# A change to a kernel

A Trainium2 kernel in raw Bass. Each change is traced through the code before it is run; then its result is given, and at the end why.

## The inputs

The reference program's inputs, by name, type and shape:

~~~text
L0_attn_x: float32 [4, 1024, 128]
L0_attn_conv_w: float32 [3, 128]
L0_attn_W_bc: float32 [128, 32]
L0_attn_b_bc: float32 [32]
L0_attn_W_dt: float32 [128, 8]
L0_attn_b_dt: float32 [8]
L0_attn_W_dtp: float32 [8, 128]
L0_attn_b_dtp: float32 [128]
L0_attn_A_log: float32 [128, 16]
L0_attn_Dcoeff: float32 [128]
L0_ffn_w_gate: float32 [352, 128]
L0_ffn_w_up: float32 [352, 128]
L0_ffn_w_down: float32 [128, 352]
~~~

## The kernel

This version passes the check below.

~~~python
import concourse.bass as bass
from concourse import mybir
from contextlib import ExitStack
fp32 = mybir.dt.float32
bf16 = mybir.dt.bfloat16
u16 = mybir.dt.uint16
ALU = mybir.AluOpType
ACT = mybir.ActivationFunctionType
AX = mybir.AxisListType
BATCH, LENGTH, D = 4, 1024, 128
N = 16
RANK = 8
INNER = 352
UNIT = 512
UNITS = BATCH * LENGTH // UNIT
TILES = UNIT // 128
E = 128 // N
GROUPS = D // E
QUAD = 32
QUADS = D // QUAD
PARTS = 3
STACK = PARTS * QUAD
BLOCK = 16
CHUNKS = [(0, 128), (128, 128), (256, 96)]
EPS = 1e-5
GROUP_OF = [(k % QUADS) * (GROUPS // QUADS) + k // QUADS for k in range(GROUPS)]
RESTACKS = PARTS * QUADS
DB = 4
PRODUCTS = 8
ODD_STATES = 4
EXPONENT, MAGIC = 0x7F80, 1.5 * 2.0 ** 22
TIE_DOWN = 1.0 - 2.0 ** -23
DVE_PREP, DVE_GATE, DVE_QUANT, DVE_DOWN = 1, 10, 6, 2
ACT_PREP = 1
POOL_NORM = 1
MULTIPLES = (2, 4, 6, 8, 10, 16, 2 * GROUPS, 2 * (2 + 4), 2 * DVE_GATE, 32 * RESTACKS)
def blocked(t):
    return t.rearrange("p (b k) -> p b k", k=BLOCK)
def spread_out(t):
    return t.rearrange("p (b a) -> p b a", a=1).broadcast_to([t.shape[0], t.shape[1], BLOCK])
FIRST_PAIR = 1
class Unit:
    def __init__(self, first, pair=None, multiples=None):
        self.first, self.pair, self.multiples = first, pair, multiples
    def at(self, each, more=0):
        if self.pair is None:
            return self.first * each + more
        return self.multiples[2 * each] + (self.first * each + more)
    def nth(self, each, more=0):
        if self.pair is None:
            return self.first // 2 * each + more
        return self.multiples[each] + (self.first // 2 * each + more)
    def beyond(self, n):
        return self.first + (0 if self.pair is None else 2 * FIRST_PAIR) >= n
def run(engine, step, multiples):
    def units(i, *loop):
        return [Unit(i + n, *loop) if loop or 0 <= i + n < UNITS else None for n in (1, 0, -1, -2, -3)]
    for i in range(-1, 2 * FIRST_PAIR + 1):
        step(*units(i), i % 2)
    with engine.Fori(FIRST_PAIR, UNITS // 2 - 1) as pair:
        of_pair = {m: engine.snap(pair * m) for m in multiples}
        step(*units(1, pair, of_pair), 1)
        step(*units(2, pair, of_pair), 0)
    for i in range(UNITS - 1, UNITS + 3):
        step(*units(i), i % 2)
def later(s, a, k, ahead, p):
    k += ahead
    unit, k, p = (s, k, p) if k < GROUPS else (a, k - GROUPS, 1 - p)
    return (unit, k, p) if unit is not None else None
class Order:
    def __init__(self, engine, semaphore, per_unit):
        self.engine, self.semaphore, self.per_unit = engine, semaphore, per_unit
        self.counted = None
    def unit(self, u):
        self.u, self.n = u, 0
    def mark(self, instruction):
        self.n += 1
        return instruction.then_inc(self.semaphore, 1)
    def need(self):
        self.engine.wait_ge(self.semaphore, self.u.at(self.per_unit, self.n))
def wait_apart(engine, register, met, semaphore, u, each, more):
    value = u.at(each, more)
    if u.pair is not None:
        engine.reg_mov(register, value)
        value = engine.snap(register)
    engine.wait_ge(met, 1)
    engine.wait_ge(semaphore, value)
def build(nc, x, conv_w, w_bc, b_bc, w_dt, b_dt, w_dtp, b_dtp, a_log, dcoeff, w_gate, w_up, w_down, out):
    x_tiles = x.rearrange("b (h q p) d -> (b h) p q d", p=128, q=TILES)
    out_tiles = out.rearrange("b (h q p) d -> (b h) p q d", p=128, q=TILES)
    x_rows = x.rearrange("b l d -> d (b l)")
    ctx = ExitStack()
    with ctx:
        ctx.enter_context(nc.allow_non_contiguous_dma(reason="small weights by column; one row of x per unit"))
        def sb(name, shape, dt=fp32):
            return ctx.enter_context(nc.sbuf_tensor(name, shape, dt))
        def pb(name, shape):
            return ctx.enter_context(nc.psum_tensor(name, shape, fp32))
        def sem(name):
            return ctx.enter_context(nc.semaphore(name))
        ident = sb("ident", [128, 128])
        spread = sb("spread", [STACK, GROUPS // QUADS, N, E], bf16)
        member = sb("member", [128, N, E])
        member_e = sb("member_e", [128, E])
        gather = sb("gather", [128, GROUPS // QUADS, QUAD])
        wbc = sb("wbc", [128, 2 * N])
        wbc_rep = sb("wbc_rep", [128, 2, N, E])
        bbc_rep = sb("bbc_rep", [128, 2])
        wdt_t = sb("wdt_t", [RANK, D])
        bdt = sb("bdt", [RANK, 1])
        wdtp = sb("wdtp", [RANK, D])
        bdtp = sb("bdtp", [D, 1])
        wz = sb("wz", [D, D])
        bz = sb("bz", [D, 1])
        alog = sb("alog", [128, GROUPS])
        aexp = sb("aexp", [128, GROUPS])
        aneg = sb("aneg", [128, GROUPS])
        taps = sb("taps", [128, 3])
        dskip = sb("dskip", [128, 1])
        dskip1 = sb("dskip1", [128, 1])
        tap_diag = sb("tap_diag", [128, 3, 128])
        skip_diag = sb("skip_diag", [128, 128])
        half = sb("half", [128, TILES])
        WCOLS = 2 * 3 * D + INNER
        gate_t = sb("gate_t", [128, INNER])
        up_t = sb("up_t", [128, INNER])
        down_t = sb("down_t", [128, 3, D])
        x_tok = [sb(f"x_tok{h}", [128, TILES, D]) for h in range(2)]
        x_feat = [sb(f"x_feat{h}", [128, UNIT + 2]) for h in range(2)]
        tanh_c = sb("tanh_c", [128, UNIT])
        u_feat = sb("u_feat", [128, UNIT])
        z_log = sb("z_log", [128, UNIT])
        z_relu = sb("z_relu", [128, UNIT])
        dtx = sb("dtx", [128, 2, UNIT])
        rest = sb("rest", [128, 2, UNIT])
        parts = sb("parts", [128, PARTS, 2, UNIT], bf16)
        stack = [sb(f"stack{h}", [STACK, QUADS, 2, UNIT], bf16) for h in range(2)]
        b_rep = [sb(f"b_rep{h}", [128, UNIT]) for h in range(2)]
        c_rep = [sb(f"c_rep{h}", [128, UNIT]) for h in range(2)]
        db = [sb(f"db{j}", [128, UNIT]) for j in range(DB)]
        states = [sb("states0", [128, GROUPS, UNIT]), sb("states1", [128, ODD_STATES, UNIT])]
        product = sb("product", [128, PRODUCTS, UNIT])
        r_feat = sb("r_feat", [128, UNIT])
        norm_bufs = [(sb(f"stats{n}", [128, TILES, 6]), sb(f"moments{n}", [128, TILES, 2]),
                      sb(f"var_eps{n}", [128, TILES]), sb(f"mean_neg{n}", [128, TILES]),
                      sb(f"rstd{n}", [128, TILES]), sb(f"shift{n}", [128, TILES])) for n in range(2)]
        x1 = [sb(f"x1_{h}", [128, TILES, D]) for h in range(2)]
        xq = sb("xq", [128, TILES, D])
        xq_t = sb("xq_t", [128, UNIT])
        gate_tanh = sb("gate_tanh", [128, 2, INNER])
        hidden = sb("hidden", [128, TILES, INNER])
        up = sb("up", [128, TILES, INNER])
        hq = sb("hq", [128, TILES, INNER])
        hq_t = sb("hq_t", [128, 3, UNIT])
        res2 = sb("res2", [128, TILES, D])
        y_all = sb("y_all", [128, UNITS, TILES * D])
        class Quant:
            def __init__(self, name, width):
                blocks = width // BLOCK
                self.amax, self.scale, self.recip, self.inv = (
                    sb(f"{name}_{what}", [128, blocks]) for what in ("amax", "scale", "recip", "inv"))
                self.norm, self.sum = (sb(f"{name}_{what}", [128, width]) for what in ("norm", "sum"))
                self.magic = sb(f"{name}_magic", [128, width], bf16)
        qx = Quant("qx", TILES * D)
        qh = Quant("qh", TILES * INNER)
        def flat(t):
            return t.rearrange("p q d -> p (q d)")
        wraw, wquant = flat(hidden[:])[:, 0:WCOLS], flat(hq[:])[:, 0:WCOLS]
        ps_decay = [pb(f"ps_decay{j}", [128, UNIT]) for j in range(2)]
        ps_dtx = [pb(f"ps_dtx{j}", [128, UNIT]) for j in range(2)]
        ps_y = pb("ps_y", [128, UNIT])
        ps_prep = pb("ps_prep", [128, UNIT])
        ps_f1 = pb("ps_f1", [128, 512])
        ps_f2 = pb("ps_f2", [128, 512])
        ps_gate = (ps_f1, ps_prep)
        vec_in = sem("vec_in")
        w_in = sem("w_in")
        masks = sem("masks")
        small = sem("small")
        decay_in = sem("decay_in")
        selectors = sem("selectors")
        z_weights = sem("z_weights")
        setup_order = sem("setup_order")
        wq_ready = sem("wq_ready")
        wt_ready = sem("wt_ready")
        wt_taken = sem("wt_taken")
        x_in = [sem(f"x_in{h}") for h in range(2)]
        halo_in = [sem(f"halo_in{h}") for h in range(2)]
        prep_mm = sem("prep_mm")
        prep_evac = sem("prep_evac")
        tanh_done = sem("tanh_done")
        u_done = sem("u_done")
        z_order = sem("z_order")
        z_evac = sem("z_evac")
        log_done = sem("log_done")
        prep_order = sem("prep_order")
        dtx_done = sem("dtx_done")
        part_done = sem("part_done")
        rest_done = sem("rest_done")
        low_part_done = sem("low_part_done")
        stacked = sem("stacked")
        dt_rep = sem("dt_rep")
        dtx_rep = sem("dtx_rep")
        decay_done = sem("decay_done")
        db_done = sem("db_done")
        scan_done = sem("scan_done")
        product_done = sem("product_done")
        sum_done = sem("sum_done")
        res_done = sem("res_done")
        gate_order = sem("gate_order")
        gate_mm = sem("gate_mm")
        var_done = [sem(f"var_done{n}") for n in range(2)]
        norm_order = [sem(f"norm_order{n}") for n in range(2)]
        shift_done = [sem(f"shift_done{n}") for n in range(2)]
        x1_done = sem("x1_done")
        x_code_done = sem("x_code_done")
        xq_done = sem("xq_done")
        xq_evac = sem("xq_evac")
        tanh_g_done = sem("tanh_g_done")
        silu_done = sem("silu_done")
        up_evac = sem("up_evac")
        hidden_done = sem("hidden_done")
        quant_order = sem("quant_order")
        h_inv_done = sem("h_inv_done")
        h_norm_done = sem("h_norm_done")
        h_code_done = sem("h_code_done")
        hq_done = sem("hq_done")
        down_mm = sem("down_mm")
        hq_evac = sem("hq_evac")
        down_order = sem("down_order")
        res2_done = sem("res2_done")
        y_done = sem("y_done")
        stored = sem("stored")
        block = ctx.enter_context(nc.Block())
        @block.sync
        def _(sp):
            def load(a, o):
                unit = sp.snap(a.at(1))
                if a.beyond(2):
                    sp.wait_ge(prep_mm, a.at(5, -2 * 5 + 1))
                sp.dma_start(x_tok[o][:], x_tiles[bass.ds(unit, 1)].rearrange("a p q d -> (a p) q d"))\
                  .then_inc(x_in[o], 16)
            def load_halo(a, o):
                row = sp.snap(a.at(UNIT, -1 if o else UNIT))
                if a.beyond(2):
                    sp.wait_ge(sum_done, a.at(GROUPS // QUADS, 1 - 2 * GROUPS // QUADS))
                halo = x_feat[1][:, 0:1] if o else x_feat[0][:, UNIT + 1:UNIT + 2]
                sp.dma_start(halo, x_rows[:, bass.ds(row, 1)]).then_inc(halo_in[o], 16)
            load(Unit(0), 0)
            for dst, src in (
                (taps[:], conv_w.rearrange("k d -> d k")), (wdt_t[:], w_dt.rearrange("d r -> r d")), (wdtp[:], w_dtp),
                (bdt[:], b_dt.rearrange("(p a) -> p a", a=1)),
                (bdtp[:], b_dtp.rearrange("(p a) -> p a", a=1)),
                (wbc[:], w_bc),
                (dskip[:], dcoeff.rearrange("(p a) -> p a", a=1)),
            ):
                sp.dma_start(dst, src).then_inc(vec_in, 16)
            for j, (start, rows) in enumerate(CHUNKS):
                for i, w in enumerate((w_gate, w_up)):
                    sp.dma_start(wraw[0:rows, (i * 3 + j) * D:(i * 3 + j + 1) * D],
                                 w[start:start + rows, :]).then_inc(w_in, 16)
            sp.dma_start(wraw[:, 6 * D:6 * D + INNER], w_down).then_inc(w_in, 16)
            def restack(a, o):
                for c in range(PARTS):
                    if c < 2:
                        sp.wait_ge(part_done, a.at(2, c + 1))
                    else:
                        sp.wait_ge(low_part_done, a.at(1, 1))
                    for q in range(QUADS):
                        sp.dma_start(stack[o][c * QUAD:(c + 1) * QUAD, q, :, :],
                                     parts[q * QUAD:(q + 1) * QUAD, c, :, :]).then_inc(stacked, 16)
            def step(a, s, f, g, h, p):
                if a is not None:
                    if a.beyond(1):
                        load(a, 1 - p)
                    load_halo(a, 1 - p)
                    restack(a, 1 - p)
                if h is not None:
                    unit = sp.snap(h.at(1))
                    sp.wait_ge(y_done, h.at(1, 1))
                    sp.dma_start(out_tiles[bass.ds(unit, 1)].rearrange("a p q d -> (a p) q d"),
                                 y_all[:, bass.ds(unit, 1), :].rearrange("p a (q d) -> p (a q) d", d=D))\
                      .then_inc(stored, 16)
            run(sp, step, (2, 4, 2 * (GROUPS // QUADS), 10, 16, 2 * UNIT))
            sp.wait_ge(stored, 16 * UNITS)
        @block.scalar
        def _(act):
            a_view = a_log.rearrange("(g e) n -> e n g", e=E)
            b_view = b_bc.rearrange("(k n) -> n k", k=2)
            for e in range(E):
                act.dma_start(alog[e:128:E, :], a_view[e]).then_inc(decay_in, 16)
                act.dma_start(bbc_rep[e:128:E, :], b_view).then_inc(decay_in, 16)
            order = Order(act, z_order, ACT_PREP)
            counted = act.alloc_register("act_counted")
            def decay(s, k):
                act.wait_ge(dt_rep, s.at(GROUPS, k + 1))
                g = GROUP_OF[k]
                nc.scalar.activation(ps_decay[k % 2][:], ps_decay[k % 2][:], ACT.Exp,
                                     scale=aneg[:, g:g + 1]).then_inc(decay_done, 1)
            def setup_decay():
                act.wait_ge(decay_in, 16 * 2 * E)
                act.wait_ge(vec_in, 16 * 7)
                nc.scalar.activation(aexp[:], alog[:], ACT.Exp).then_inc(small, 1)
                act.wait_ge(small, 1)
                nc.scalar.activation(aneg[:], aexp[:], ACT.Copy, scale=-1.0).then_inc(small, 1)
                act.wait_ge(z_weights, 1)
                nc.scalar.activation(wz[:], ps_f1[:, 0:D], ACT.Copy).then_inc(small, 1)
                nc.scalar.activation(bz[:], ps_f1[:, D:D + 1], ACT.Identity, bias=bdtp[:]).then_inc(small, 1)
                act.wait_ge(small, 4)
            def setup_weights(slot):
                if slot == 13:
                    act.wait_ge(wt_ready, 1)
                    nc.scalar.activation(gate_t[:], ps_f1[:, 0:INNER], ACT.Copy).then_inc(wt_taken, 1)
                    act.wait_ge(wt_ready, 2)
                    nc.scalar.activation(up_t[:], ps_f2[:, 0:INNER], ACT.Copy).then_inc(wt_taken, 1)
                if slot == 15:
                    act.wait_ge(wt_ready, 3)
                    for j, (_, rows) in enumerate(CHUNKS):
                        nc.scalar.activation(down_t[0:rows, j, :], ps_f1[0:rows, j * D:(j + 1) * D],
                                             ACT.Copy).then_inc(wt_taken, 1)
            def prep(a, o, slot):
                if slot == 0:
                    act.wait_ge(prep_mm, a.at(5, 1))
                    if a.beyond(2):
                        act.wait_ge(sum_done, a.at(GROUPS // QUADS, 1 - 2 * GROUPS // QUADS))
                    nc.scalar.activation(x_feat[o][:, 1:UNIT + 1], ps_prep[:], ACT.Copy).then_inc(prep_evac, 1)
                if slot == 3:
                    act.wait_ge(prep_mm, a.at(5, 2))
                    if a.beyond(1):
                        act.wait_ge(u_done, a.at(1))
                    nc.scalar.activation(tanh_c[:], ps_prep[:], ACT.Tanh).then_inc(tanh_done, 1)
                if slot == 5:
                    act.wait_ge(prep_mm, a.at(5, 3))
                    if a.beyond(1):
                        act.wait_ge(dtx_done, a.at(1))
                    nc.scalar.activation(z_relu[:], ps_prep[:], ACT.Relu, bias=bz[:])
                    order.unit(a)
                    order.mark(nc.scalar.activation(z_log[:], ps_prep[:], ACT.Abs, bias=bz[:]))
                    order.need()
                    nc.scalar.activation(z_log[:], z_log[:], ACT.Exp, scale=-1.0).then_inc(z_evac, 1)
                if slot == 6:
                    act.wait_ge(z_evac, a.at(1, 1))
                    nc.scalar.activation(z_log[:], z_log[:], ACT.Ln, bias=1.0).then_inc(log_done, 1)
                if slot == 8:
                    act.wait_ge(dtx_done, a.at(1, 1))
                    if a.beyond(1):
                        act.wait_ge(stacked, a.at(16 * RESTACKS))
                    nc.scalar.activation(parts[:, 0], dtx[:], ACT.Copy).then_inc(part_done, 1)
                if slot == 10:
                    act.wait_ge(rest_done, a.at(1, 1))
                    nc.scalar.activation(parts[:, 1], rest[:], ACT.Copy).then_inc(part_done, 1)
                if slot == 8:
                    act.wait_ge(prep_mm, a.at(5, 4))
                    if a.beyond(2):
                        act.wait_ge(db_done, a.at(GROUPS, -GROUPS))
                    nc.scalar.activation(b_rep[o][:], ps_prep[:], ACT.Identity,
                                         bias=bbc_rep[:, 0:1]).then_inc(prep_evac, 1)
                if slot == 10:
                    act.wait_ge(prep_mm, a.at(5, 5))
                    if a.beyond(2):
                        act.wait_ge(product_done, a.at(GROUPS, -GROUPS))
                    nc.scalar.activation(c_rep[o][:], ps_prep[:], ACT.Identity,
                                         bias=bbc_rep[:, 1:2]).then_inc(prep_evac, 1)
            def gate(f, o, slot):
                if slot == 2:
                    act.wait_ge(sum_done, f.at(GROUPS // QUADS, GROUPS // QUADS))
                    nc.scalar.activation(r_feat[:], ps_y[:], ACT.Copy).then_inc(res_done, 1)
                if slot == 6:
                    act.wait_ge(shift_done[0], f.at(1, 1))
                    if f.beyond(2):
                        act.wait_ge(res2_done, f.at(1, -1))
                    for i in range(TILES):
                        last = nc.scalar.activation(x1[o][:, i, :], ps_f1[:, i * D:(i + 1) * D], ACT.Identity,
                                                    scale=norm_bufs[0][4][:, i:i + 1],
                                                    bias=norm_bufs[0][5][:, i:i + 1])
                    last.then_inc(x1_done, 1)
                if slot == 10:
                    act.wait_ge(gate_mm, f.at(2 + TILES, 2))
                    nc.scalar.activation(xq_t[:], ps_f1[:], ACT.Copy).then_inc(xq_evac, 1)
                if 11 <= slot < 15:
                    i = slot - 11
                    act.wait_ge(gate_mm, f.at(2 + TILES, 3 + i))
                    if f.beyond(1) or i >= 2:
                        act.wait_ge(silu_done, f.at(TILES, i - 1))
                    nc.scalar.activation(gate_tanh[:, i % 2, :], ps_gate[i % 2][:, 0:INNER], ACT.Tanh,
                                         scale=0.5).then_inc(tanh_g_done, 1)
                    if i == 0 and f.beyond(1):
                        act.wait_ge(hidden_done, f.at(TILES))
                    nc.scalar.activation(up[:, i, :], ps_f2[:, 0:INNER], ACT.Copy).then_inc(up_evac, 1)
            def down(h, slot):
                if slot in (1, 2):
                    for j in ((0, 1) if slot == 1 else (2,)):
                        rows = CHUNKS[j][1]
                        act.wait_ge(down_mm, h.at(4, 1 + j))
                        nc.scalar.activation(hq_t[0:rows, j, :], (ps_f2 if j == 1 else ps_f1)[0:rows, :],
                                             ACT.Copy).then_inc(hq_evac, 1)
                if slot == 15:
                    wait_apart(act, counted, decay_done, shift_done[1], h, 1, 1)
                    for i in range(TILES):
                        last = nc.scalar.activation(
                            y_all[:, bass.ds(h.at(1), 1), i * D:(i + 1) * D].rearrange("p a d -> p (a d)"),
                            res2[:, i, :], ACT.Identity,
                            scale=norm_bufs[1][4][:, i:i + 1], bias=norm_bufs[1][5][:, i:i + 1])
                    last.then_inc(y_done, 1)
            def step(a, s, f, g, h, p):
                for k in range(GROUPS):
                    if k == 2 and a is not None and not a.beyond(1):
                        setup_decay()
                    at = later(s, a, k, 1, p)
                    if at:
                        decay(*at[:2])
                    if s is not None:
                        if not s.beyond(1):
                            setup_weights(k)
                    if h is not None:
                        down(h, k)
                    if f is not None:
                        gate(f, 1 - p, k)
                    if a is not None:
                        prep(a, 1 - p, k)
            run(act, step, MULTIPLES)
        @block.gpsimd
        def _(pool):
            nc.gpsimd.memset(ident[:], 0.0).then_inc(masks, 1)
            nc.gpsimd.memset(spread[:], 0.0).then_inc(masks, 1)
            nc.gpsimd.memset(member[:], 0.0).then_inc(masks, 1)
            nc.gpsimd.memset(half[:], -0.5).then_inc(masks, 1)
            pool.wait_ge(masks, 4)
            nc.gpsimd.affine_select(out=ident[:], in_=ident[:], compare_op=ALU.not_equal, fill=1.0, base=0,
                                    pattern=[[-1, 128]], channel_multiplier=1).then_inc(masks, 1)
            nc.gpsimd.affine_select(out=member[:], in_=member[:], compare_op=ALU.not_equal, fill=1.0, base=0,
                                    pattern=[[-E, N], [-1, E]], channel_multiplier=1).then_inc(masks, 1)
            for c in range(PARTS):
                pool.wait_ge(masks, 6 + c)
                nc.gpsimd.affine_select(out=spread[:], in_=spread[:], compare_op=ALU.not_equal, fill=1.0,
                                        base=-QUAD * c, pattern=[[-E, GROUPS // QUADS], [0, N], [-1, E]],
                                        channel_multiplier=1).then_inc(masks, 1)
            orders = [Order(pool, norm_order[n], POOL_NORM) for n in range(2)]
            def times_c(s, k, p):
                pool.wait_ge(scan_done, s.at(GROUPS, k + 1))
                if k == 0:
                    pool.wait_ge(prep_evac, s.at(3, 3))
                if k % QUADS == 0 and (s.beyond(1) or k >= PRODUCTS):
                    pool.wait_ge(sum_done, s.at(GROUPS // QUADS, (k - PRODUCTS) // QUADS + 1))
                state = states[p][:, k % states[p].shape[1], :]
                nc.gpsimd.tensor_tensor(product[:, k % PRODUCTS, :], state, c_rep[p][:],
                                        ALU.mult).then_inc(product_done, 1)
            def norm(u, n):
                _, _, var_eps, mean_neg, rstd, shift = norm_bufs[n]
                pool.wait_ge(var_done[n], u.at(1, 1))
                orders[n].unit(u)
                orders[n].mark(nc.gpsimd.tensor_tensor(rstd[:], var_eps[:], half[:], ALU.pow))
                orders[n].need()
                nc.gpsimd.tensor_tensor(shift[:], mean_neg[:], rstd[:], ALU.mult).then_inc(shift_done[n], 1)
            def prep(a, slot):
                if slot == 11:
                    pool.wait_ge(part_done, a.at(2, 2))
                    if a.beyond(1):
                        pool.wait_ge(stacked, a.at(16 * RESTACKS))
                    nc.gpsimd.tensor_tensor(parts[:, 2], rest[:], parts[:, 1], ALU.subtract)\
                      .then_inc(low_part_done, 1)
            def gate(f, slot):
                if slot == 4:
                    norm(f, 0)
                if slot == 9:
                    pool.wait_ge(x_code_done, f.at(1, 1))
                    if f.beyond(1):
                        pool.wait_ge(gate_mm, f.at(2 + TILES, 2 - 2 - TILES))
                    nc.gpsimd.tensor_tensor(blocked(flat(xq[:])), blocked(qx.norm[:]),
                                            spread_out(qx.scale[:]), ALU.mult).then_inc(xq_done, 1)
            def times_up(f, i):
                pool.wait_ge(silu_done, f.at(TILES, i + 1))
                pool.wait_ge(up_evac, f.at(TILES, i + 1))
                nc.gpsimd.tensor_tensor(hidden[:, i, :], hidden[:, i, :], up[:, i, :], ALU.mult).then_inc(hidden_done, 1)
            def quant(g, slot):
                if slot == 6:
                    pool.wait_ge(h_inv_done, g.at(1, 1))
                    nc.gpsimd.tensor_tensor(blocked(qh.norm[:]), blocked(flat(hidden[:])),
                                            spread_out(qh.inv[:]), ALU.mult).then_inc(h_norm_done, 1)
                if slot == 13:
                    pool.wait_ge(h_code_done, g.at(1, 1))
                    if g.beyond(1):
                        pool.wait_ge(down_mm, g.at(4, -1))
                    nc.gpsimd.tensor_tensor(blocked(flat(hq[:])), blocked(qh.norm[:]),
                                            spread_out(qh.scale[:]), ALU.mult).then_inc(hq_done, 1)
            def step(a, s, f, g, h, p):
                for k in range(GROUPS):
                    if s is not None:
                        times_c(s, k, p)
                    if h is not None and k == 5:
                        norm(h, 1)
                    if g is not None:
                        quant(g, k)
                    if k == 0 and g is not None:
                        times_up(g, 3)
                    if f is not None:
                        gate(f, k)
                    if k >= 13 and f is not None:
                        times_up(f, k - 13)
                    if a is not None:
                        prep(a, k)
            run(pool, step, MULTIPLES)
        @block.vector
        def _(dve):
            setup = Order(dve, setup_order, 0)
            order_p = Order(dve, prep_order, DVE_PREP)
            order_g = Order(dve, gate_order, DVE_GATE)
            order_q = Order(dve, quant_order, DVE_QUANT)
            order_d = Order(dve, down_order, DVE_DOWN)
            counted = dve.alloc_register("dve_counted")
            setup.unit(Unit(0))
            setup.mark(nc.vector.memset(wraw[96:128, 2 * D:3 * D], 0.0))
            setup.mark(nc.vector.memset(wraw[96:128, 5 * D:6 * D], 0.0))
            setup.mark(nc.vector.memset(x_feat[0][:, 0:1], 0.0))
            setup.mark(nc.vector.memset(x_feat[1][:, UNIT + 1:UNIT + 2], 0.0))
            setup.mark(nc.vector.memset(gather[:], 0.0))
            dve.wait_ge(masks, 6)
            dve.wait_ge(vec_in, 16 * 7)
            for i in range(3):
                nc.vector.tensor_scalar(tap_diag[:, i], ident[:], taps[:, i:i + 1], 0.5, ALU.mult, ALU.mult)
            for i in range(2):
                nc.vector.tensor_copy(
                    wbc_rep[:, i], wbc[:, i * N:(i + 1) * N].rearrange("p (n a) -> p n a", a=1)
                    .broadcast_to([128, N, E]))
            setup.mark(nc.vector.tensor_scalar(dskip1[:], dskip[:], 1.0, None, ALU.add))
            setup.mark(nc.vector.tensor_reduce(out=member_e[:], in_=member[:].rearrange("p n e -> p e n"),
                                               axis=AX.X, op=ALU.add))
            setup.need()
            for j in range(GROUPS // QUADS):
                nc.vector.tensor_copy(gather[:, j, j * E:(j + 1) * E], member_e[:])
            nc.vector.tensor_scalar(skip_diag[:], ident[:], dskip1[:], None, ALU.mult).then_inc(selectors, 1)
            def quant_op(n, src, dst, b, order, width, twice=1.0):
                blocks = width // BLOCK
                magic, norm = b.magic[:, 0:width], b.norm[:, 0:width]
                if n == 0:
                    return nc.vector.tensor_reduce(out=b.amax[:, 0:blocks], in_=blocked(src), axis=AX.X,
                                                   op=ALU.max, apply_absolute_value=True)
                if n == 1:
                    return nc.vector.tensor_scalar(b.scale[:, 0:blocks], b.amax[:, 0:blocks], 1.0 / (6.0 * twice),
                                                   1e-12, ALU.mult, ALU.max)
                if n == 2:
                    return nc.vector.reciprocal(b.recip[:, 0:blocks], b.scale[:, 0:blocks])
                if n == 3:
                    return nc.vector.tensor_scalar(b.inv[:, 0:blocks], b.recip[:, 0:blocks], TIE_DOWN / twice,
                                                   None, ALU.mult)
                if n == 4:
                    return nc.vector.tensor_tensor(blocked(norm), blocked(src), spread_out(b.inv[:, 0:blocks]),
                                                   ALU.mult)
                if n == 5:
                    high = norm.bitcast(u16).rearrange("p (w two) -> p w two", two=2)[:, :, 1]
                    return nc.vector.tensor_scalar(magic.bitcast(u16), high, EXPONENT, None, ALU.bitwise_and)
                if n == 6:
                    return nc.vector.tensor_scalar(magic, magic, 1.0, MAGIC, ALU.max, ALU.mult)
                if n == 7:
                    return nc.vector.tensor_tensor(b.sum[:, 0:width], norm, magic, ALU.add)
                if n == 8:
                    return nc.vector.tensor_tensor(norm, b.sum[:, 0:width], magic, ALU.subtract)
                return nc.vector.tensor_tensor(blocked(dst), blocked(norm), spread_out(b.scale[:, 0:blocks]),
                                               ALU.mult)
            def setup_weights(slot):
                if 1 <= slot <= 10:
                    if slot == 1:
                        dve.wait_ge(w_in, 16 * 7)
                    n = slot - 1
                    setup.need()
                    last = quant_op(n, wraw, wquant, qh, setup, WCOLS)
                    if n < 9:
                        setup.mark(last)
                    else:
                        last.then_inc(wq_ready, 1)
            def times_b(s, k, p):
                if k == 0:
                    dve.wait_ge(prep_evac, s.at(3, 2))
                dve.wait_ge(dtx_rep, s.at(GROUPS, k + 1))
                if s.beyond(1) or k >= DB:
                    dve.wait_ge(scan_done, s.at(GROUPS, k - DB + 1))
                nc.vector.tensor_tensor(db[k % DB][:], ps_dtx[k % 2][:], b_rep[p][:], ALU.mult).then_inc(db_done, 1)
            def scan(s, k, p):
                if p == 1 and k >= ODD_STATES:
                    dve.wait_ge(product_done, s.at(GROUPS, k - ODD_STATES + 1))
                elif s.beyond(2):
                    dve.wait_ge(product_done, s.at(GROUPS, k - 2 * GROUPS + (GROUPS if p else 0) + 1))
                dve.wait_ge(decay_done, s.at(GROUPS, k + 1))
                dve.wait_ge(db_done, s.at(GROUPS, k + 1))
                nc.vector.tensor_tensor_scan(
                    out=states[p][:, k % states[p].shape[1], :], data0=ps_decay[k % 2][:], data1=db[k % DB][:],
                    initial=states[0][:, k, UNIT - 1:UNIT] if p else 0.0,
                    op0=ALU.mult, op1=ALU.add).then_inc(scan_done, 1)
            def prep(a, o, slot):
                if slot == 3:
                    dve.wait_ge(tanh_done, a.at(1, 1))
                    if a.beyond(1):
                        dve.wait_ge(prep_mm, a.at(5))
                    nc.vector.scalar_tensor_tensor(
                        out=u_feat[:], in0=tanh_c[:], scalar=1.0, in1=ps_prep[:],
                        op0=ALU.add, op1=ALU.mult).then_inc(u_done, 1)
                if slot == 7:
                    order_p.need()
                    assert order_p.n == DVE_PREP
                    nc.vector.tensor_tensor(dtx[:, 1, :], dtx[:, 0, :], x_feat[o][:, 1:UNIT + 1],
                                            ALU.mult).then_inc(dtx_done, 1)
                if slot == 9:
                    dve.wait_ge(part_done, a.at(2, 1))
                    if a.beyond(1):
                        dve.wait_ge(low_part_done, a.at(1))
                    nc.vector.tensor_tensor(rest[:], dtx[:], parts[:, 0], ALU.subtract).then_inc(rest_done, 1)
            def dt(a):
                dve.wait_ge(log_done, a.at(1, 1))
                if a.beyond(1):
                    dve.wait_ge(part_done, a.at(2))
                order_p.unit(a)
                order_p.mark(nc.vector.tensor_tensor(dtx[:, 0, :], z_relu[:], z_log[:], ALU.add))
            def moments_of(n, order, src, first):
                stats, moments, var_eps, mean_neg, _, _ = norm_bufs[n]
                if first:
                    for i in range(TILES):
                        last = nc.vector.bn_stats(stats[:, i, :], src[:, i, :])
                    return order.mark(last)
                wait_apart(dve, counted, selectors, order.semaphore, order.u, order.per_unit, order.n)
                for i in range(TILES):
                    last = nc.vector.bn_aggr(moments[:, i, :], stats[:, i, :])
                order.mark(last)
                order.need()
                nc.vector.tensor_scalar(mean_neg[:], moments[:, :, 0], -1.0, None, ALU.mult)
                return nc.vector.tensor_scalar(var_eps[:], moments[:, :, 1], EPS, None, ALU.add)\
                         .then_inc(var_done[n], 1)
            def gate(f, o, slot, early):
                tok = ps_f1[:, :].rearrange("p (q d) -> p q d", q=TILES)
                src = flat(x1[o][:])
                places = {(6, False): (0,), (7, True): (1,), (7, False): (2, 3), (8, True): (4,),
                          (8, False): (5, 6), (9, True): (7,), (9, False): (8,)}
                if (slot, early) == (4, True):
                    order_g.unit(f)
                    dve.wait_ge(gate_mm, f.at(2 + TILES, 1))
                    moments_of(0, order_g, tok, True)
                if (slot, early) == (4, False):
                    moments_of(0, order_g, tok, False)
                for n in places.get((slot, early), ()):
                    if n == 0:
                        dve.wait_ge(x1_done, f.at(1, 1))
                        if f.beyond(1):
                            dve.wait_ge(xq_done, f.at(1))
                    else:
                        order_g.need()
                    last = quant_op(n, src, None, qx, order_g, TILES * D)
                    if n < 8:
                        order_g.mark(last)
                    else:
                        last.then_inc(x_code_done, 1)
                        assert order_g.n == DVE_GATE, order_g.n
                if slot >= 12 and not early:
                    i = slot - 12
                    if i == 0 and f.beyond(1):
                        dve.wait_ge(h_norm_done, f.at(1))
                    dve.wait_ge(tanh_g_done, f.at(TILES, i + 1))
                    nc.vector.scalar_tensor_tensor(
                        out=hidden[:, i, :], in0=gate_tanh[:, i % 2, :], scalar=1.0, in1=ps_gate[i % 2][:, 0:INNER],
                        op0=ALU.add, op1=ALU.mult).then_inc(silu_done, 1)
            def quant(g, slot, early):
                places = {(2, False): (0,), (3, True): (1,), (3, False): (2,), (4, True): (3,),
                          (10, False): (5,), (11, True): (6,), (11, False): (7,), (12, False): (8,)}
                for n in places.get((slot, early), ()):
                    if n == 0:
                        order_q.unit(g)
                        dve.wait_ge(hidden_done, g.at(TILES, TILES))
                        if g.beyond(1):
                            dve.wait_ge(hq_done, g.at(1))
                    elif n == 5:
                        dve.wait_ge(h_norm_done, g.at(1, 1))
                    else:
                        order_q.need()
                    last = quant_op(n, flat(hidden[:]), None, qh, order_q, TILES * INNER, 2.0)
                    if n == 3:
                        last.then_inc(h_inv_done, 1)
                    elif n == 8:
                        last.then_inc(h_code_done, 1)
                        assert order_q.n == DVE_QUANT, order_q.n
                    else:
                        order_q.mark(last)
            def down(h, o, slot, early):
                if (slot, early) == (4, False):
                    dve.wait_ge(down_mm, h.at(4, 4))
                    nc.vector.tensor_tensor(flat(res2[:]), ps_f2[:], flat(x1[o][:]), ALU.add).then_inc(res2_done, 1)
                if (slot, early) == (5, True):
                    order_d.unit(h)
                    dve.wait_ge(res2_done, h.at(1, 1))
                    moments_of(1, order_d, res2, True)
                if (slot, early) == (5, False):
                    moments_of(1, order_d, res2, False)
                    assert order_d.n == DVE_DOWN, order_d.n
            def step(a, s, f, g, h, p):
                for k in range(GROUPS):
                    at = later(s, a, k, 1, p)
                    if at:
                        times_b(*at)
                    if k == 7 and a is not None:
                        dt(a)
                    for early in (True, False):
                        if not early and s is not None:
                            scan(s, k, p)
                            if not s.beyond(1):
                                setup_weights(k)
                        if h is not None:
                            down(h, 1 - p, k, early)
                        if g is not None:
                            quant(g, k, early)
                        if f is not None:
                            gate(f, 1 - p, k, early)
                    if a is not None:
                        prep(a, 1 - p, k)
            run(dve, step, MULTIPLES)
        @block.tensor
        def _(pe):
            pe.wait_ge(masks, 9)
            pe.wait_ge(selectors, 1)
            nc.tensor.matmul(ps_f1[:, 0:D], wdt_t[:], wdtp[:], start=True, stop=True)
            nc.tensor.matmul(ps_f1[:, D:D + 1], wdtp[:], bdt[:], start=True, stop=True).then_inc(z_weights, 1)
            def setup_weights(slot):
                if slot == 12:
                    pe.wait_ge(wq_ready, 1)
                    for i, bank in enumerate((ps_f1, ps_f2)):
                        for j, (start, rows) in enumerate(CHUNKS):
                            last = nc.tensor.transpose(bank[:, start:start + rows],
                                                       wquant[0:rows, (i * 3 + j) * D:(i * 3 + j + 1) * D],
                                                       ident[0:rows, 0:rows])
                        last.then_inc(wt_ready, 1)
                if slot == 14:
                    pe.wait_ge(wt_taken, 1)
                    for j, (start, rows) in enumerate(CHUNKS):
                        last = nc.tensor.transpose(ps_f1[0:rows, j * D:(j + 1) * D],
                                                   wquant[:, 6 * D + start:6 * D + start + rows], ident[:])
                    last.then_inc(wt_ready, 1)
            def decay_of(s, k, p):
                g = GROUP_OF[k]
                if k == 0:
                    pe.wait_ge(stacked, s.at(16 * RESTACKS, 16 * RESTACKS))
                if s.beyond(1) or k >= 2:
                    pe.wait_ge(scan_done, s.at(GROUPS, k - 1))
                nc.tensor.matmul(ps_decay[k % 2][:], spread[:, g % (GROUPS // QUADS)],
                                 stack[p][:, g // (GROUPS // QUADS), 0, :], start=True, stop=True).then_inc(dt_rep, 1)
            def dtx_of(s, k, p):
                g = GROUP_OF[k]
                if k == 0:
                    pe.wait_ge(stacked, s.at(16 * RESTACKS, 16 * RESTACKS))
                if s.beyond(1) or k >= 2:
                    pe.wait_ge(db_done, s.at(GROUPS, k - 1))
                nc.tensor.matmul(ps_dtx[k % 2][:], spread[:, g % (GROUPS // QUADS)],
                                 stack[p][:, g // (GROUPS // QUADS), 1, :], start=True, stop=True).then_inc(dtx_rep, 1)
            def sum_states(s, m, p):
                if m == 0 and s.beyond(1):
                    pe.wait_ge(res_done, s.at(1))
                pe.wait_ge(product_done, s.at(GROUPS, (m + 1) * QUADS))
                if m == 0:
                    for q in range(QUADS):
                        nc.tensor.matmul(ps_y[q * QUAD:(q + 1) * QUAD, :], skip_diag[:, q * QUAD:(q + 1) * QUAD],
                                         x_feat[p][:, 1:UNIT + 1], start=True, stop=False)
                for q in range(QUADS):
                    last = nc.tensor.matmul(ps_y[q * QUAD:(q + 1) * QUAD, :], gather[:, m],
                                            product[:, (m * QUADS + q) % PRODUCTS, :],
                                            start=False, stop=(m == GROUPS // QUADS - 1))
                last.then_inc(sum_done, 1)
            def prep(a, o, slot):
                if slot == 0:
                    pe.wait_ge(x_in[o], a.nth(16, 16))
                    if a.beyond(1):
                        pe.wait_ge(prep_evac, a.at(3))
                    if a.beyond(3):
                        pe.wait_ge(silu_done, a.at(TILES, -2 * TILES))
                    for i in range(TILES):
                        last = nc.tensor.transpose(ps_prep[:, i * 128:(i + 1) * 128], x_tok[o][:, i, :], ident[:])
                    last.then_inc(prep_mm, 1)
                if slot == 2:
                    pe.wait_ge(prep_evac, a.at(3, 1))
                    pe.wait_ge(halo_in[o], a.nth(16, 16))
                    for i in range(3):
                        last = nc.tensor.matmul(ps_prep[:], tap_diag[:, i], x_feat[o][:, i:i + UNIT],
                                                start=(i == 0), stop=(i == 2))
                    last.then_inc(prep_mm, 1)
                if slot == 4:
                    if not a.beyond(1):
                        pe.wait_ge(small, 4)
                    pe.wait_ge(u_done, a.at(1, 1))
                    nc.tensor.matmul(ps_prep[:], wz[:], u_feat[:], start=True, stop=True).then_inc(prep_mm, 1)
                if slot == 6:
                    pe.wait_ge(z_evac, a.at(1, 1))
                    nc.tensor.matmul(ps_prep[:], wbc_rep[:, 0], u_feat[:], start=True, stop=True).then_inc(prep_mm, 1)
                if slot == 9:
                    pe.wait_ge(prep_evac, a.at(3, 2))
                    nc.tensor.matmul(ps_prep[:], wbc_rep[:, 1], u_feat[:], start=True, stop=True).then_inc(prep_mm, 1)
            def gate(f, a, slot):
                if slot == 3:
                    pe.wait_ge(res_done, f.at(1, 1))
                    if f.beyond(2):
                        pe.wait_ge(hq_evac, f.at(3, -3))
                    elif f.beyond(1):
                        pe.wait_ge(up_evac, f.at(TILES))
                    for i in range(TILES):
                        last = nc.tensor.transpose(ps_f1[:, i * D:(i + 1) * D], r_feat[:, i * 128:(i + 1) * 128],
                                                   ident[:])
                    last.then_inc(gate_mm, 1)
                if slot == 10:
                    pe.wait_ge(x1_done, f.at(1, 1))
                    pe.wait_ge(xq_done, f.at(1, 1))
                    for i in range(TILES):
                        last = nc.tensor.transpose(ps_f1[:, i * 128:(i + 1) * 128], xq[:, i, :], ident[:])
                    last.then_inc(gate_mm, 1)
                if 11 <= slot < 15:
                    i = slot - 11
                    if i == 0:
                        pe.wait_ge(xq_evac, f.at(1, 1))
                        if f.beyond(2):
                            pe.wait_ge(res2_done, f.at(1, -1))
                        elif f.beyond(1):
                            pe.wait_ge(up_evac, f.at(TILES))
                        else:
                            pe.wait_ge(wt_taken, 5)
                    elif i == 1:
                        if a is not None:
                            pe.wait_ge(prep_evac, a.at(3, 3))
                    else:
                        pe.wait_ge(silu_done, f.at(TILES, i - 1))
                    nc.tensor.matmul(ps_gate[i % 2][:, 0:INNER], xq_t[:, i * 128:(i + 1) * 128], gate_t[:],
                                     start=True, stop=True)
                    if i:
                        pe.wait_ge(up_evac, f.at(TILES, i))
                    nc.tensor.matmul(ps_f2[:, 0:INNER], xq_t[:, i * 128:(i + 1) * 128], up_t[:],
                                     start=True, stop=True).then_inc(gate_mm, 1)
            def down(h, g, slot):
                if slot in (1, 2):
                    if slot == 1:
                        pe.wait_ge(hq_done, h.at(1, 1))
                        if g is not None:
                            pe.wait_ge(silu_done, g.at(TILES, TILES))
                            pe.wait_ge(up_evac, g.at(TILES, TILES))
                    else:
                        pe.wait_ge(hq_evac, h.at(3, 1))
                    for j in ((0, 1) if slot == 1 else (2,)):
                        start, rows = CHUNKS[j]
                        bank = ps_f2 if j == 1 else ps_f1
                        for i in range(TILES):
                            last = nc.tensor.transpose(bank[0:rows, i * 128:(i + 1) * 128],
                                                       hq[:, i, start:start + rows], ident[:])
                        last.then_inc(down_mm, 1)
                if slot == 3:
                    pe.wait_ge(hq_evac, h.at(3, 3))
                    for i in range(TILES):
                        for j, (_, rows) in enumerate(CHUNKS):
                            last = nc.tensor.matmul(ps_f2[:, i * D:(i + 1) * D], hq_t[0:rows, j, i * 128:(i + 1) * 128],
                                                    down_t[0:rows, j, :], start=(j == 0), stop=(j == 2))
                    last.then_inc(down_mm, 1)
            def step(a, s, f, g, h, p):
                for k in range(GROUPS):
                    at = later(s, a, k, 1, p)
                    if at:
                        decay_of(*at)
                    at = later(s, a, k, 2, p)
                    if at:
                        dtx_of(*at)
                    if s is not None:
                        if k % QUADS == 1 and k > QUADS:
                            sum_states(s, k // QUADS - 1, p)
                        if not s.beyond(1):
                            setup_weights(k)
                    if k == 2 and f is not None:
                        sum_states(f, GROUPS // QUADS - 1, 1 - p)
                    if k == 2 and h is not None:
                        down(h, g, k)
                    if f is not None:
                        gate(f, a, k)
                    if k != 2 and h is not None:
                        down(h, g, k)
                    if a is not None:
                        prep(a, 1 - p, k)
            run(pe, step, MULTIPLES)
_INS = ['L0_attn_x', 'L0_attn_conv_w', 'L0_attn_W_bc', 'L0_attn_b_bc', 'L0_attn_W_dt', 'L0_attn_b_dt',
        'L0_attn_W_dtp', 'L0_attn_b_dtp', 'L0_attn_A_log', 'L0_attn_Dcoeff', 'L0_ffn_w_gate', 'L0_ffn_w_up',
        'L0_ffn_w_down']
def kernel(**inputs):
    import numpy as _np
    import concourse.bacc as _bacc
    from concourse.bass_utils import run_bass_kernel_spmd as _run
    nc = _bacc.Bacc("TRN2", target_bir_lowering=False, num_devices=1)
    arrays, args = {}, []
    for name in _INS:
        a = _np.ascontiguousarray(inputs[name])
        arrays[f"in_{name}"] = a
        args.append(nc.dram_tensor(f"in_{name}", a.shape, mybir.dt.from_np(a.dtype), kind="ExternalInput").ap())
    args.append(nc.dram_tensor("out_0", (BATCH, LENGTH, D), fp32, kind="ExternalOutput").ap())
    build(nc, *args)
    r = _run(nc, [arrays], core_ids=[0])
    return r.results[0]["out_0"]
~~~

## The check

Each version is built for the chip and then run in the instruction-level simulator with its race detector on. The run must end, and the outputs must be finite and agree with the reference within bounds. A version can fail by a data race, a semaphore race, a deadlock, NaN or inf, wrong values, a read of memory that it has not written, or a refusal by the build. The simulator fills memory that was never written with NaN and refuses most reads of bytes that still belong to an earlier tile.

## Change 1, to the kernel above

~~~diff
--- before.py
+++ after.py
@@ -260,8 +260,8 @@
                     sp.dma_start(wraw[0:rows, (i * 3 + j) * D:(i * 3 + j + 1) * D],
                                  w[start:start + rows, :]).then_inc(w_in, 16)
             sp.dma_start(wraw[:, 6 * D:6 * D + INNER], w_down).then_inc(w_in, 16)
-            def restack(a, o):
-                for c in range(PARTS):
+            def restack(a, o, which):
+                for c in which:
                     if c < 2:
                         sp.wait_ge(part_done, a.at(2, c + 1))
                     else:
@@ -269,18 +269,22 @@
                     for q in range(QUADS):
                         sp.dma_start(stack[o][c * QUAD:(c + 1) * QUAD, q, :, :],
                                      parts[q * QUAD:(q + 1) * QUAD, c, :, :]).then_inc(stacked, 16)
+            def store(h):
+                unit = sp.snap(h.at(1))
+                sp.wait_ge(y_done, h.at(1, 1))
+                sp.dma_start(out_tiles[bass.ds(unit, 1)].rearrange("a p q d -> (a p) q d"),
+                             y_all[:, bass.ds(unit, 1), :].rearrange("p a (q d) -> p (a q) d", d=D))\
+                  .then_inc(stored, 16)
             def step(a, s, f, g, h, p):
                 if a is not None:
                     if a.beyond(1):
                         load(a, 1 - p)
                     load_halo(a, 1 - p)
-                    restack(a, 1 - p)
+                    restack(a, 1 - p, (0, 1))
                 if h is not None:
-                    unit = sp.snap(h.at(1))
-                    sp.wait_ge(y_done, h.at(1, 1))
-                    sp.dma_start(out_tiles[bass.ds(unit, 1)].rearrange("a p q d -> (a p) q d"),
-                                 y_all[:, bass.ds(unit, 1), :].rearrange("p a (q d) -> p (a q) d", d=D))\
-                      .then_inc(stored, 16)
+                    store(h)
+                if a is not None:
+                    restack(a, 1 - p, (2,))
             run(sp, step, (2, 4, 2 * (GROUPS // QUADS), 10, 16, 2 * UNIT))
             sp.wait_ge(stored, 16 * UNITS)
         @block.scalar
@@ -394,7 +398,7 @@
                         act.wait_ge(down_mm, h.at(4, 1 + j))
                         nc.scalar.activation(hq_t[0:rows, j, :], (ps_f2 if j == 1 else ps_f1)[0:rows, :],
                                              ACT.Copy).then_inc(hq_evac, 1)
-                if slot == 15:
+                if slot == 9:
                     wait_apart(act, counted, decay_done, shift_done[1], h, 1, 1)
                     for i in range(TILES):
                         last = nc.scalar.activation(
@@ -587,13 +591,6 @@
                     initial=states[0][:, k, UNIT - 1:UNIT] if p else 0.0,
                     op0=ALU.mult, op1=ALU.add).then_inc(scan_done, 1)
             def prep(a, o, slot):
-                if slot == 3:
-                    dve.wait_ge(tanh_done, a.at(1, 1))
-                    if a.beyond(1):
-                        dve.wait_ge(prep_mm, a.at(5))
-                    nc.vector.scalar_tensor_tensor(
-                        out=u_feat[:], in0=tanh_c[:], scalar=1.0, in1=ps_prep[:],
-                        op0=ALU.add, op1=ALU.mult).then_inc(u_done, 1)
                 if slot == 7:
                     order_p.need()
                     assert order_p.n == DVE_PREP
@@ -604,6 +601,13 @@
                     if a.beyond(1):
                         dve.wait_ge(low_part_done, a.at(1))
                     nc.vector.tensor_tensor(rest[:], dtx[:], parts[:, 0], ALU.subtract).then_inc(rest_done, 1)
+            def u_of(a):
+                dve.wait_ge(tanh_done, a.at(1, 1))
+                if a.beyond(1):
+                    dve.wait_ge(prep_mm, a.at(5))
+                nc.vector.scalar_tensor_tensor(
+                    out=u_feat[:], in0=tanh_c[:], scalar=1.0, in1=ps_prep[:],
+                    op0=ALU.add, op1=ALU.mult).then_inc(u_done, 1)
             def dt(a):
                 dve.wait_ge(log_done, a.at(1, 1))
                 if a.beyond(1):
@@ -693,6 +697,8 @@
                     at = later(s, a, k, 1, p)
                     if at:
                         times_b(*at)
+                    if k == 4 and a is not None:
+                        u_of(a)
                     if k == 7 and a is not None:
                         dt(a)
                     for early in (True, False):
~~~

### Trace

1. The hunks, in order.
 - SP `restack` gains `which`; it touches `stack[o]`, `parts`, `part_done`, `low_part_done`, `stacked`.
 - SP `store(h)` holds the old store lines: `y_done`, `y_all`, `stored`.
 - SP `step` becomes load, halo, restack (0,1), store, restack (2).
 - ACT `down`: the final norm moves from slot 15 to slot 9; it touches `shift_done[1]`, `res2`, `norm_bufs[1]`, `y_all`, `y_done`.
 - DVE `prep` loses its slot 3 part; `u_of(a)` holds it, and `step` calls it at k == 4 after `times_b`. It touches `tanh_c`, `ps_prep`, `u_feat`, `tanh_done`, `prep_mm`, `u_done`.

2. Restack counts. Each unit issues 8 DMAs and then 4, which is 12 = RESTACKS, so `stacked` rises by 192 per unit as before. Unit 0 reaches 192, unit 4 reaches 960, unit 7 reaches 1536. All waits on `stacked` use full totals: `a.at(16 * RESTACKS)` and `s.at(16 * RESTACKS, 16 * RESTACKS)`. Many DMAs share the semaphore, and the Trainium skill's DMA page warns that a partial value proves nothing about one DMA. Can unit a+1 fill the count for unit a? Its first restack needs `part_done`, and ACT issues that copy only after `act.wait_ge(stacked, a.at(16 * RESTACKS))`. Closed.

3. Buffers of the later part-2 restack. `parts[:, 2]` is rewritten by Pool only after its own `stacked` wait at slot 11, and this total includes part 2 of the prior unit. `stack[o]` was last read by unit a-2. In step i, a = i+1, so those matmuls belong to unit i-1. ACT slot 8 has already passed `decay(s, 9)`, which waits `dt_rep` from a PE matmul of unit i. PE matmuls complete in program order. `dtx_of(i-1, 15)` is issued before `decay_of(i, 1)`, so it is complete too. Closed for all three parts.

4. Does SP form a cycle? In a middle step i = 4: a = 5, h = 1. SP waits `part_done` 11 (ACT slot 8) and 12 (ACT slot 10), then `y_done` 2 (now ACT slot 9), then `low_part_done` 6 (Pool k = 11). PE needs the full total of unit 5 only at k = 14 (`dtx_of`, ahead 2) and k = 15. ACT slot 8 needs only unit 4's total, 960, whose last part was issued in step 3 after store(0), itself fed by ACT slot 9 of step 3. Nothing before ACT slot 9 waits on this step's restack. Closed.

5. Can ACT slot 9 obtain `shift_done[1]`? Pool calls `norm(h, 1)` at k = 5, needing `var_done[1]` from DVE at (5, False). That chain starts at `down_mm` 4 from PE slot 3, fed by `hq_evac` 3 from ACT slot 2. DVE at k = 5 needs `times_b(s, 6)`, so `dtx_rep` index 6 from PE k = 4. PE k = 4 then waits on `u_done`, from DVE k = 4. Pool at k = 0 to 5 waits on scans 0 to 5. `decay_done` supplies scans up to 5, and ACT emitted those decays by slot 4. None reaches ACT slot 9. In steps 8 to 10, s is None and the same chain stands without scans; `decay_done >= 1` already holds. Closed.

6. Overwrites around the earlier norm. ACT reads `res2` and the bufs earlier than before. The next `res2` write, DVE slot 4 of step i+1, waits `down_mm` 4, which waits `hq_evac` from ACT slot 2 of step i+1. ACT is strict FIFO by the Trainium skill's PSUM page, and that semaphore is attached to a later ACT engine instruction, so the norm precedes it. Pool's rewrite of `rstd` and `shift` follows `var_done[1]` from the same chain. `rstd` in this step is complete before `shift`, because `orders[n].need()` sits between them. Each unit has its own row of `y_all`. Closed.

7. `y_done` as a semaphore. Does the increment for h+1 run ahead of SP's wait for h? Formerly ACT slot 15 stood behind `decay` of the next unit, which needed the restack after that store. At slot 9 this protection is gone. ACT slot 8 of step i+1 waits for unit a's full `stacked`, and part 2 of unit a is now issued after `store(h)`. SP has therefore passed the wait. This holds for steps with a present, up to i = 6. At i = 7, ACT has passed `decay(7, 0)`, which needed unit 7's restack, issued after store(3). At i = 8 to 10 no restack exists. There y(5) may come before SP's wait for 5. All increments come from ACT, in order, one each, so the fifth increment alone first meets the value 5, and higher values keep it met. No other engine increments it. `stored` is awaited only at 128, once 8 stores are counted. No fault appears.

8. SP now reaches the next step's loads sooner. Was the old `y_done` wait guarding them? `load` waits `prep_mm` at 5(a-2)+1, the transposes that read `x_tok[o]`. `load_halo` waits `sum_done` at 4(a-2)+1, after both the tap matmuls and the skip matmuls of unit a-2. The PE waits on `x_in[o]` and `halo_in[o]` precede those. For a = 0 and 1 there is no previous user. The guards stand alone.

9. `u_of` at k = 4. `times_b(s, 5)` precedes it and needs `dtx_rep` for index 5, issued by PE at k = 3 after `db_done` index 3 (DVE k = 2), and `scan_done` index 1. PE first blocks on `u_done` in `prep` slot 4. No cycle. ACT tanh at slot 3 needs PE slot 2. ACT next needs u's result through `prep_mm` 3 at slot 5, while of ACT's work DVE scan 4 needs only decay 4, from ACT slot 3. At i = -1, s is None, `times_b` is skipped, and `u_of(0)` waits `tanh_done` 1 only.

10. Data of `u_of`. `ps_prep` still holds the conv result: the next PE write waits `u_done` a+1. The tanh read of the same bank is over by `tanh_done`. `u_feat` is free after `prep_mm` 5a. `tanh_c` is rewritten only after `u_done`. The operands are unchanged: one PSUM tensor input, one SBUF. DVE's order marks are on other semaphores, so their counts do not move; `dt` at k = 7 still comes later. Closed.

11. Names and registers. `store` uses `h.at(1)` and `h.at(1, 1)`, both served by multiple 2, present for SP. `counted` is still used once per ACT step. The loop's h starts at unit 0 (2·1 − 2). No space changes.

12. Weighing. The riskiest change is `y_done` at slot 9. It is closed by `act.wait_ge(stacked, a.at(16 * RESTACKS))` together with part 2 being issued after the store, and in the drain by in-order single-engine increments. The remaining doubt is how strictly the race detector treats those drain increments. The forecast is a pass.

Verdict before the run: it passes the check (chance of passing: 88 in 100).

### Result

The version passed the check.

## Why change 1 passed

A near version deadlocked:

~~~text
DeadlockException: Deadlock detected!
simulate(): machine quiescent with 5 timeline(s) still parked — deadlock:
  The program has branches, so an instruction said to be still to come may never run.
  Core 0: SP is stuck at I-4228 (UnconditionalBranch, just after kernel.py:275): stored (Sem162) is 112 and must be >= 128. Everything found on this core that adds to it has run; SP I-260 (DMACopy, kernel.py:275) is the last in program order.
  Core 0: DVE is stuck at I-4238 (EventSemaphore, just after kernel.py:629): barrier_Pool_Activation_PE_DVE_SP_release (Sem97) is 0 and must be >= 1. PL I-4243 (EventSemaphore) would add 4, but comes 1 instruction after I-4242, where PL is stuck.
[cut]
~~~

From that version to this one:

~~~diff
--- before.py
+++ after.py
@@ -261,6 +261,6 @@
                                  w[start:start + rows, :]).then_inc(w_in, 16)
             sp.dma_start(wraw[:, 6 * D:6 * D + INNER], w_down).then_inc(w_in, 16)
-            def restack(a, o):
-                for c in range(PARTS):
+            def restack(a, o, which):
+                for c in which:
                     if c < 2:
                         sp.wait_ge(part_done, a.at(2, c + 1))
@@ -270,7 +270,7 @@
                         sp.dma_start(stack[o][c * QUAD:(c + 1) * QUAD, q, :, :],
                                      parts[q * QUAD:(q + 1) * QUAD, c, :, :]).then_inc(stacked, 16)
-            def store(h, more):
-                unit = sp.snap(h.at(1, more))
-                sp.wait_ge(y_done, h.at(1, more + 1))
+            def store(h):
+                unit = sp.snap(h.at(1))
+                sp.wait_ge(y_done, h.at(1, 1))
                 sp.dma_start(out_tiles[bass.ds(unit, 1)].rearrange("a p q d -> (a p) q d"),
                              y_all[:, bass.ds(unit, 1), :].rearrange("p a (q d) -> p (a q) d", d=D))\
@@ -281,10 +281,10 @@
                         load(a, 1 - p)
                     load_halo(a, 1 - p)
-                if h is not None and h.beyond(1):
-                    store(h, -1)
+                    restack(a, 1 - p, (0, 1))
+                if h is not None:
+                    store(h)
                 if a is not None:
-                    restack(a, 1 - p)
+                    restack(a, 1 - p, (2,))
             run(sp, step, (2, 4, 2 * (GROUPS // QUADS), 10, 16, 2 * UNIT))
-            store(Unit(UNITS - 1), 0)
             sp.wait_ge(stored, 16 * UNITS)
         @block.scalar
@@ -399,5 +399,5 @@
                         nc.scalar.activation(hq_t[0:rows, j, :], (ps_f2 if j == 1 else ps_f1)[0:rows, :],
                                              ACT.Copy).then_inc(hq_evac, 1)
-                if slot == 15:
+                if slot == 9:
                     wait_apart(act, counted, decay_done, shift_done[1], h, 1, 1)
                     for i in range(TILES):
~~~

The place that breaks most easily is the count of stores. `sp.wait_ge(stored, 16 * UNITS)` needs 128, so SP must issue exactly 8. The line that gives this is `if h is not None:` followed by `store(h)`. With `h` at i-3, steps 3 to 6 store units 0 to 3 inside the loop, and steps 7 to 10 store units 4 to 7.

The near version guarded with `if h is not None and h.beyond(1):` and stored unit h-1. `beyond` is evaluated while the program is built: for a unit of the rolled loop it returns `self.first + 2 * FIRST_PAIR >= n`. For the first loop half, `h` is `Unit(-2, pair)`, so 0 >= 1 is false for both trips. At pair 1 skipping is right; at pair 2 `h` is unit 2, and the store of unit 1 is lost. Units 0, 2, 3, 4, 5, 6 and the final 7 remain: 7 stores, 7 · 16 = 112. The message says exactly this: `stored (Sem162) is 112 and must be >= 128`, with everything that adds to it already run. The other engines wait at the end barrier. The rule comes from the code: a build-time guard inside a rolled loop has, in each loop half, one value for all trips.

The second risk, `y_done` running ahead after the move to slot 9, is harmless because all its increments come from ACT, in order, one each; in steps with `a` present, placing `restack(a, 1 - p, (2,))` after the store also keeps it from running ahead. The near version kept slot 15, so its run does not test the move to slot 9.

On a chip. No chip run of this version is shown, and a pass in the simulator leaves that open.

The trace in hindsight. The forecast was right. Step 7 decided most: it tied ACT slot 8's wait on `stacked` to the part issued after `store(h)`, and treated the drain steps separately. The recounts hold: 192 per unit, `part_done` 11 and 12, `y_done` 2 and `low_part_done` 6 at i = 4, and 4a-7 for the halo wait. Step 7 took "once 8 stores are counted" without listing them; step 11 gave only the loop's first `h`. The list is units 0 to 3 in the loop and 4 to 7 after it, so 8 holds. The pass settles step 12's doubt about how the detector treats the drain increments, in the simulator only.

To carry over. When a store is delayed or moved across units in a loop that is rolled by pairs, evaluate each build-time guard such as `beyond` once per loop half, apply that value to every trip, and count the issued DMAs against the final wait.
